# A change to a kernel

A Trainium2 kernel in raw Bass. Each change is traced through the code before it is run; then its result is given, and at the end why.

## The inputs

From the reference program:

~~~python
kernel_name = 'mk_adj_resnorm_d1_adj_r2_b0c785'
_drawn_inputs = setup_inputs
def setup_inputs(seed: int=0):
    np.random.seed(seed)
    _w = jnp.asarray
    def _rec_inputs():
        import jax
        import jax.numpy as jnp
        _gk = jax.random.key(seed)
        x = -0.0005207 + 1.001 * jax.random.normal(jax.random.fold_in(_gk, 1), (4096, 128), jnp.float32)
        _a = jax.random.bernoulli(jax.random.fold_in(_gk, 2), 0.00390625, (4096, 4096))
        _a = jnp.logical_or(_a, jnp.swapaxes(_a, -1, -2))
        _a = jnp.logical_or(_a, jnp.eye(4096, dtype=bool))
        adj = _a.astype(jnp.int32)
        return (x, adj)
    x, adj = _rec_inputs()
    def _L0_gnn_setup():
        import jax, jax.numpy as jnp
        import numpy as np
        N = 4096
        IN_CH = 128
        HID = 128
        NEG_INF = -1000000000.0
        key = jax.random.key(seed)
        ks = jax.random.split(key, 7)
        inlayer = jax.random.normal(ks[0], (N, IN_CH), dtype=jnp.float32)
        adj_mat = jax.random.randint(ks[1], (N, N), 0, 2, dtype=jnp.int32)
        s0 = (6.0 / (IN_CH + HID)) ** 0.5
        s1 = (6.0 / (HID + 1)) ** 0.5
        W = jax.random.uniform(ks[2], (HID, IN_CH), jnp.float32, -s0, s0)
        w1 = jax.random.uniform(ks[3], (1, HID), jnp.float32, -s1, s1)
        b1 = jax.random.uniform(ks[4], (1,), jnp.float32, -s1, s1)
        w2 = jax.random.uniform(ks[5], (1, HID), jnp.float32, -s1, s1)
        b2 = jax.random.uniform(ks[6], (1,), jnp.float32, -s1, s1)
        return {'inlayer': inlayer, 'adj_mat': adj_mat, 'W': W, 'w1': w1, 'b1': b1, 'w2': w2, 'b2': b2}
    _L0_gnn_all = _L0_gnn_setup()
    _L0_gnn_in = {k: v for k, v in _L0_gnn_all.items() if k in ('W', 'w1', 'b1', 'w2', 'b2')}
    del _L0_gnn_all
    return {'x': x, 'adj': adj, 'L0_gnn_W': _L0_gnn_in['W'], 'L0_gnn_w1': _L0_gnn_in['w1'], 'L0_gnn_b1': _L0_gnn_in['b1'], 'L0_gnn_w2': _L0_gnn_in['w2'], 'L0_gnn_b2': _L0_gnn_in['b2']}
def setup_inputs(seed=0):
    import zlib
    import numpy as np
    out = dict(_drawn_inputs(seed))
    spreads = {}
    factors = {}
    for name, (base, spread) in spreads.items():
        noise = np.random.default_rng([zlib.crc32(name.encode()), seed]).standard_normal(out[name].shape)
        drawn = base * np.exp(spread * noise) if base else spread * noise
        out[name] = jnp.asarray(drawn.astype(out[name].dtype))
    for name, factor in factors.items():
        out[name] = (out[name] * factor).astype(out[name].dtype)
    return out
~~~

## The kernel

This version passes the check below. Parts that the changes do not touch are left out, as marked.

~~~python
from contextlib import ExitStack
import concourse.bass as bass
from concourse import mybir
ALU = mybir.AluOpType
ACT = mybir.ActivationFunctionType
F32 = mybir.dt.float32
F16 = mybir.dt.float16
BF16 = mybir.dt.bfloat16
FP8 = mybir.dt.float8e5
I32 = mybir.dt.int32
U32 = mybir.dt.uint32
I8 = mybir.dt.int8
AX_X = mybir.AxisListType.X
P = 128
SQ = 32
# ... lines 16 to 18 left out
SCALE = 64.0
LOW = 2048.0
# ... lines 21 to 23 left out
X_MAX = 510.0
X_MIN = 0.25
# ... lines 26 to 28 left out
def gat_kernel(nc, x, adj, W, w1, b1, w2, b2, out):
    N, D = x.shape
    NT = N // P
    QT = 4
    NQ = NT // QT
    A = P // SQ
    JA = N // A
    NK = JA // SQ
    KB = 4
    NB = NK // KB
    G = P // SQ
    DV = D + 1
    BCH = 4
    CN = NK // BCH
    NXB = NK // KB
    TB = G * JA
    adj_v = adj.rearrange("(t s g) (a c) -> t a s g c", s=SQ, g=G, a=A)
    x_cols = x.rearrange("(a b r k) d -> a r b (k d)", a=A, b=NB, r=SQ)
# ... lines 47 to 49 left out
    with ExitStack() as ctx:
        def sb(name, shape, dt):
            return ctx.enter_context(nc.sbuf_tensor(name, shape, dt))
        def sem(name):
            return ctx.enter_context(nc.semaphore(name))
        nat = sb("nat", [P, QT, TB], I32)
        mn = sb("mn", [P, 2, TB], I8)
        sgn = sb("sgn", [P, QT, TB], I8)
        msk = sb("msk", [P, QT, 2, TB], I8)
        bt = sb("bt", [P, 2, NK * 2 * DV], F16)
# ... lines 60 to 66 stand in the diff
        ybuf = post.rearrange("p s m c d -> p (s m c d)")[:, 0:NK * D].rearrange("p (h n d) -> p h n d", h=BCH, n=CN)
        mn_w = [mn[:, i].bitcast(U32) for i in range(2)]
        sgn_w = [sgn[:, i].bitcast(U32) for i in range(QT)]
        turned = [msk[:, i, 1].bitcast(U32) for i in range(QT)]
        plus_w = [msk[:, i, 0].bitcast(U32) for i in range(QT)]
        mask_f = [[msk[:, i, m].bitcast(FP8).rearrange("p (b i k) -> p b k i", b=NB, k=KB) for m in range(2)]
                  for i in range(QT)]
# ... lines 74 to 87 stand in the diff
        f1s = sb("f1s", [P, A, NK], F32)
        alike = sb("alike", [P, P], F32)
# ... lines 90 to 96 stand in the diff
        rng = sb("rng", [P, 4], F32)
        flag = sb("flag", [P, 1], I32)
        nF2 = sb("nF2", [P, 1], F32)
# ... lines 100 to 105 stand in the diff
        ac = sb("ac", [P, 2, NT], F32)
        xt8 = sb("xt8", [P, NB], F32)
        xt1 = sb("xt1", [P, 1], F32)
        xeps = sb("xeps", [P, DV], F32)
        ntot = sb("ntot", [P, QT, DV], F32)
        rec = sb("rec", [P, QT], F32)
        bns = sb("bns", [P, 2, QT, 6], F32)
        mv = sb("mv", [P, 2, QT, 2], F32)
# ... lines 114 to 118 left out
        rec_l, vpe_l, rstd_l, nmr_l = (own[:, i] for i in range(4))
        gnmax = sb("gnmax", [P, 1], F32)
        gden = sb("gden", [P, 1], F32)
        ps = ctx.enter_context(nc.psum_tensor("ps", [P, 8, 512], F32))
        STAT_BANK = (3, 7)
        FIRST = 2
        F2_PE = (0, 2)
        F2_AT = (FIRST * KB, NK - FIRST * KB)
# ... lines 127 to 133 stand in the diff
        ident_zero = sem("ident_zero")
        same_step = sem("same_step")
        consts_ready = sem("consts_ready")
        pick_ready = sem("pick_ready")
# ... lines 138 to 144 stand in the diff
        w12_ready = sem("w12_ready")
        x_turned = sem("x_turned")
        xT_ready = sem("xT_ready")
        f1_made = sem("f1_made")
        f1s_ready = sem("f1s_ready")
        alike_ready = sem("alike_ready")
# ... lines 151 to 157 stand in the diff
        diag_ready = sem("diag_ready")
        gst_made = sem("gst_made")
        gst_ready = sem("gst_ready")
        nF2_ready = sem("nF2_ready")
        rng_step = sem("rng_step")
        exp_ready = sem("exp_ready")
        cs_ready = [sem(f"cs_ready{m}") for m in range(2)]
        den_hi = [sem(f"den_hi{m}") for m in range(2)]
        den_ready = [sem(f"den_ready{m}") for m in range(2)]
# ... lines 167 to 171 left out
        hi_ready = [sem(f"hi_ready{m}") for m in range(2)]
# ... lines 173 to 217 left out
        def xl_chunk(h):
            return xl.rearrange("p (n d) -> p n d", n=NK)[:, h * CN:(h + 1) * CN, :]
# ... lines 220 to 227 left out
        def load_x(eng, a, h):
            bs = slice(h * NB // BCH, (h + 1) * NB // BCH)
            eng.dma_start(xl[a * SQ:(a + 1) * SQ, :].rearrange("r (b n) -> r b n", b=NB)[:, bs],
                          x_cols[a][:, bs]).then_inc(xl_in[h], 16)
# ... lines 232 to 234 left out
        def store_last(eng, c, w, g):
            eng.dma_start(out_g[NQ - 1, g][:, c:c + w],
                          post[g * SQ:(g + 1) * SQ, 1, 0, c:c + w, 0:D]).then_inc(last_stored, 16)
        @block.sync
        def _(sp):
            def load_near(t, c):
                for a in range(A // 2):
# ... lines 242 to 246 left out
            sp.dma_start(wsb[:, :], W).then_inc(w_in, 16)
            for h in range(BCH):
                for a in range(A // 2):
# ... lines 250 to 255 left out
            with sp.If(go):
# ... lines 257 to 268 left out
                for i, (c, w) in enumerate(((0, 2), (2, 1))):
# ... lines 270 to 278 left out
            with sp.Else():
                for c in range(QT):
                    sp.wait_ge(nat_in[c], 16 * A * (2 if c < AHEAD else 1))
# ... lines 282 to 290 left out
                                         ybt[g * SQ:(g + 1) * SQ, 1, 0, :]).then_inc(g_stored, 16)
                        sp.wait_ge(g_stored, 16 * G * (QT * q + c + 1))
                        apart(sp)
            sp.nop()
        @block.gpsimd
        def _(pool):
            pool.memset(ident[:, :], 0.0).then_inc(ident_zero, 1)
            pool.memset(ones[:, :], 1.0)
# ... lines 299 to 304 stand in the diff
            pool.wait_ge(same_step, 1)
            pool.affine_select(out=same[:, :], in_=same[:, :], compare_op=ALU.is_ge, fill=0.0, base=0,
                               pattern=[[-SQ, A], [0, SQ]], channel_multiplier=1).then_inc(same_step, 1)
# ... lines 308 to 313 stand in the diff
                pool.dma_start(xn[g * SQ:(g + 1) * SQ, :, :], x_g[g]).then_inc(xn_in, 16)
            pool.wait_ge(f1n_ready, G)
            pool.wait_ge(gst_ready, 2)
            pool.tensor_scalar(gsum[:, :], f1n[:, :], gst[:, 0:1], None, ALU.add).then_inc(row_step, 1)
            pool.tensor_scalar(ea[:, 1, :], f1n[:, :], NEG_SLOPE, None, ALU.mult).then_inc(row_step, 1)
            pool.wait_ge(row_step, 2)
            pool.tensor_scalar(mrow[:, :], gsum[:, :], 0.0, NEG_SLOPE, ALU.min, ALU.mult).then_inc(row_step, 1)
            pool.tensor_scalar(ea[:, 0, :], gsum[:, :], 0.0, None, ALU.max).then_inc(row_step, 1)
            pool.wait_ge(row_step, 4)
            pool.tensor_tensor(mrow[:, :], mrow[:, :], ea[:, 0, :], ALU.add).then_inc(row_step, 1)
            pool.wait_ge(row_step, 5)
            pool.tensor_tensor(ea[:, 0, :], gsum[:, :], mrow[:, :], ALU.subtract)
            pool.tensor_tensor(ea[:, 1, :], ea[:, 1, :], mrow[:, :], ALU.subtract).then_inc(ea_ready, 1)
            pool.tensor_tensor(rng[:, 0:1], gst[:, 0:1], gst[:, 1:2], ALU.add).then_inc(rng_step, 1)
            pool.tensor_scalar(rng[:, 1:2], gst[:, 0:1], gst[:, 1:2], None, ALU.max).then_inc(rng_step, 1)
# ... lines 329 to 336 stand in the diff
            pool.wait_ge(rng_step, 8)
            pool.tensor_tensor(rng[:, 0:1], rng[:, 0:1], rng[:, 1:2], ALU.mult).then_inc(rng_step, 1)
            pool.wait_ge(rng_step, 9)
            pool.tensor_scalar(flag[:, :], rng[:, 0:1], rng[:, 2:3], None, ALU.mult).then_inc(flag_ready, 1)
            go = fast(pool)
            with pool.If(go):
                def rows(q, s):
                    pool.wait_ge(mv_ready, q + 1)
                    apart(pool)
                    pool.tensor_scalar(nmr[:, s], mv[:, s, :, 0], -1.0, None, ALU.mult)
                    pool.tensor_scalar(vpe[:, :], mv[:, s, :, 1], EPS, None, ALU.add).then_inc(pool_step, 1)
# ... lines 348 to 350 left out
                    pool.tensor_tensor(nmr[:, s], nmr[:, s], rstd[:, s], ALU.mult).then_inc(rstd_ready, 1)
# ... lines 352 to 362 left out
                for i, (c, w) in enumerate(((0, 2), (2, 1), (3, 1))):
# ... lines 364 to 366 left out
                    if c < QT - 1:
                        pool.tensor_scalar(nmr_l[:, c:c + w], mv[:, 1, c:c + w, 0], -1.0, None,
                                           ALU.mult).then_inc(last_scale_step, 1)
                        pool.wait_ge(last_scale_step, 2 * i + 1)
                        pool.wait_ge(last_rstd_ready, i + 1)
                        pool.tensor_tensor(nmr_l[:, c:c + w], nmr_l[:, c:c + w], rstd_l[:, c:c + w],
                                           ALU.mult).then_inc(last_scale_step, 1)
            with pool.Else():
                with pool.Fori(0, NT) as t:
                    pool.wait_ge(mv_ready, t + 1)
                    apart(pool)
                    pool.tensor_scalar(vpe[:, 0:1], mv[:, 0, 0, 1:2], EPS, None, ALU.add).then_inc(pool_step, 1)
                    pool.wait_ge(pool_step, t + 1)
                    pool.tensor_tensor(rstd[:, 0, 0:1], vpe[:, 0:1], mhalf[:, 0:1], ALU.pow).then_inc(g_rstd, 1)
            pool.nop()
        @block.scalar
# ... lines 383 to 390 stand in the diff
                if h == 1:
                    act.wait_ge(consts_ready, 1)
                    act.activation(ac[:, 0, 0:1], ones[:, 0:1], ACT.Copy)
            def load_far(t, c):
                for a in range(A // 2, A):
                    load_part(act, t, c, a)
            def signs(t, c, between=None):
                for g in range(G):
                    ins = act.activation(sgn[:, c, g * JA:(g + 1) * JA], f2b[:, :], ACT.Sign,
                                         bias=nf1l[:, bass.ds(G * t + g, 1)], scale=-1.0)
                    if g == 1 and between:
                        between()
                ins.then_inc(sign_ready, 1)
            def xT_out(b):
# ... lines 405 to 416 stand in the diff
                act.activation(btv[m][:, :, D], src[:, :], ACT.Copy, scale=SCALE).then_inc(den_hi[m], 1)
            def scale_act(h):
                act.wait_ge(cs_ready[0], 1)
                act.wait_ge(table_ready[1], h + 1)
                for i in range(CN):
                    ins = act.activation(ybuf[:, h, i], xl_chunk(h)[:, i], ACT.Copy,
                                         scale=cs[:, 0, h * CN + i:h * CN + i + 1])
                ins.then_inc(y_act, 1)
            def rows_out():
                act.wait_ge(nf1_made, 2)
                for g in range(G):
                    rows = slice(g * SQ, (g + 1) * SQ)
                    act.activation(f1n[rows, :], ps[rows, 6, 128:256].rearrange("p (t g) -> p t g", g=G)[:, :, g],
                                   ACT.Copy, scale=-1.0).then_inc(f1n_ready, 1)
                act.activation(nf1l[:, FIRST * KB:], ps[:, 6, 128 + FIRST * KB:256], ACT.Copy).then_inc(nf1l_ready, 1)
                act.wait_ge(xsum_made, 1)
                act.activation(xeps[:, 0:D], ps[:, 0, 0:D], ACT.Copy, scale=LOW * TINY / N).then_inc(xeps_ready, 1)
            def split_x(m, h):
                if m == 0 and h < 2:
# ... lines 436 to 441 stand in the diff
                               scale=1.0 / LOW).then_inc(hi_ready[m], 1)
# ... lines 443 to 458 stand in the diff
            signs(0, 0, between=lambda: xT_out(5))
            load_far(3, 3)
            split_x(1, 0)
            xT_out(6)
            act.wait_ge(nF2_ready, 1)
            act.activation(be[:, :], f2l[:, :], ACT.Exp, bias=nF2[:, 0:1]).then_inc(exp_ready, 1)
            scales(0, be)
            split_x(1, 1)
# ... lines 467 to 475 stand in the diff
            act.wait_ge(cast_done, 2)
            load_far(QT + 1, 1)
            scale_act(1)
            split_x(0, 1)
            split_x(0, 2)
            split_x(0, 3)
            act.wait_ge(nf1l_ready, 2)
# ... lines 483 to 490 left out
            act.activation(ac[:, 0, :], ac[:, 0, :], ACT.Copy, scale=0.5).then_inc(rows_ready, 1)
            go = fast(act)
            with act.If(go):
# ... lines 494 to 499 left out
                def evacuate(q, s, c):
# ... lines 501 to 503 left out
                    for m in range(2):
                        ins = act.activation(post[:, s, m, c, :], ps[:, 2 * c + m, 0:2 * DV], ACT.Copy,
                                             scale=ac[:, m, bass.ds(QT * q + c, 1)])
                    ins.then_inc(sums_out, 1)
                def normalise(q, s):
                    act.wait_ge(rstd_ready, q + 1)
                    for c in range(QT):
                        ins = act.activation(ybt[:, s, c, :], ybt[:, s, c, :], ACT.Identity,
                                             bias=nmr[:, s, c:c + 1], scale=rstd[:, s, c:c + 1])
                    ins.then_inc(out_ready, 1)
# ... lines 514 to 537 left out
                def evacuate_minus(c):
                    t = NT - QT + c
                    act.wait_ge(minus_made, t - EARLY + 1)
                    act.activation(post[:, 1, 1, c, :], ps[:, 2 * c + 1, 0:2 * DV], ACT.Copy,
                                   scale=ac[:, 1, t:t + 1]).then_inc(sums_out, 1)
                def normalise_last(i, c, w):
                    act.wait_ge(last_scale_step, 2 * (i + 1))
                    for k in range(c, c + w):
                        rows = post[:, 1, 0, k, 0:D]
                        ins = act.activation(rows, rows, ACT.Identity, bias=nmr_l[:, k:k + 1],
                                             scale=rstd_l[:, k:k + 1])
                    ins.then_inc(last_ready, 1)
# ... lines 550 to 557 left out
                for g in range(G // 2, G):
                    store_last(act, QT - 1, 1, g)
            with act.Else():
                P_nat = sgn[:, :].rearrange("p t n -> p (t n)").bitcast(F32)
                with act.Fori(0, NT) as t:
                    act.wait_ge(g_max_ready, t + 1)
                    act.activation(P_nat, P_nat, ACT.Exp, bias=gnmax[:, 0:1],
                                   accum_out=gden[:, 0:1]).then_inc(g_exp_ready, 1)
# ... lines 566 to 582 stand in the diff
                              ).then_inc(f2b_ready, 1)
            def spread_f1(part, n0, n1, bank, at):
                w = n1 - n0
                dve.wait_ge(f1_made, part + 1)
                dve.scalar_tensor_tensor(out=f1s[:, :, n0:n1],
                                         in0=ps[:, bank, None, at:at + w].to_broadcast([P, A, w]),
                                         scalar=b12[:, 0:1],
                                         in1=same.rearrange("p (a s) -> p a s", a=A)[:, :, 0:1].to_broadcast([P, A, w]),
                                         op0=ALU.add, op1=ALU.mult).then_inc(f1s_ready, 1)
            def stat_max(j, c0, c1):
                w = c1 - c0
                dve.wait_ge(stat_turned, j + 1)
                dve.tensor_reduce(stmax[0:w, j:j + 1], ps[0:w, STAT_BANK[j], P:2 * P], AX_X,
                                  ALU.max).then_inc(stmax_ready, 1)
                dve.wait_ge(stmax_ready, j + 1)
                dve.tensor_scalar(stdiag[0:w, c0:c1], ident[0:w, 0:w], stmax[0:w, j:j + 1], None,
                                  ALU.mult).then_inc(diag_ready, 1)
            def stat_out(j, c0, c1):
                dve.wait_ge(gst_made, j + 1)
                dve.tensor_copy(gst[:, c0:c1], ps[:, STAT_BANK[j], 64 + c0:64 + c1]).then_inc(gst_ready, 1)
                dve.wait_ge(gst_ready, j + 1)
            def scale_x(m, h):
                part = slice(h * CN, (h + 1) * CN)
                dve.tensor_tensor(ybuf[:, h], xl_chunk(h), cs[:, m, part, None].to_broadcast([P, CN, D]),
                                  ALU.mult).then_inc(y_ready[m], 1)
            def low_x(m, h):
                part = slice(h * CN, (h + 1) * CN)
# ... lines 610 to 619 stand in the diff
            def combine(t, c):
                dve.wait_ge(cast_done, t + 1)
                dve.wait_ge(sign_ready, t + 1)
                dve.scalar_tensor_tensor(out=mn_w[c % 2], in0=sgn_w[c], scalar=MINUS, in1=mn_w[c % 2],
                                         op0=ALU.bitwise_xor, op1=ALU.bitwise_and).then_inc(comb_done, 1)
            def turn(t, c):
                dve.wait_ge(comb_done, t + 1)
                if not (isinstance(t, int) and t < QT):
# ... lines 628 to 632 left out
                dve.tensor_scalar(plus_w[c], turned[c], PLUS, 1, ALU.bitwise_and,
                                  ALU.logical_shift_right).then_inc(plus_ready, 1)
            dve.wait_ge(consts_ready, 1)
            dve.tensor_reduce(pick[:, :], ident.rearrange("p (a r) -> p r a", a=A), AX_X,
                              ALU.add).then_inc(pick_ready, 1)
            dve.wait_ge(pick_ready, 1)
            dve.tensor_scalar(alike.rearrange("p (c s) -> p c s", c=A), pick[:, None, :].to_broadcast([P, A, SQ]),
                              -1.0, None, ALU.mult).then_inc(alike_ready, 1)
# ... lines 641 to 665 stand in the diff
            dve.wait_ge(cs_ready[1], 1)
            scale_x(1, 0)
            stat_max(0, 0, 2)
            scale_x(1, 1)
# ... lines 670 to 696 stand in the diff
            plus(0, 0)
            low_x(0, 0)
            plus(1, 1)
            stat_out(1, 2, 4)
            low_x(0, 1)
            low_x(0, 2)
            low_x(0, 3)
            cast(2, 2, 0)
# ... lines 705 to 708 left out
            cast(3, 3, 0)
# ... lines 710 to 714 left out
            with dve.If(go):
                def pair(u, q, h):
                    for t, c in [(2 * u + i, 2 * h + i) for i in range(2)]:
                        cast(t, c, q)
# ... lines 719 to 721 left out
                def moments(q, s):
# ... lines 723 to 726 left out
                    dve.tensor_tensor(post[:, s, 0], post[:, s, 0], post[:, s, 1], ALU.add).then_inc(sums_added, 1)
                    dve.wait_ge(sums_added, q + 1)
                    dve.tensor_tensor(post[:, s, 1, :, 0:DV], post[:, s, 0, :, DV:2 * DV],
                                      xeps[:, None, :].to_broadcast([P, QT, DV]), ALU.add).then_inc(low_lifted, 1)
                    dve.wait_ge(low_lifted, q + 1)
                    dve.scalar_tensor_tensor(out=ntot[:, :, :], in0=post[:, s, 1, :, 0:DV], scalar=1.0 / LOW,
                                             in1=post[:, s, 0, :, 0:DV], op0=ALU.mult,
                                             op1=ALU.add).then_inc(total_ready, 1)
                    dve.wait_ge(total_ready, q + 1)
                    dve.reciprocal(rec[:, :], ntot[:, :, D]).then_inc(rec_ready, 1)
# ... lines 737 to 740 left out
                    for c in range(QT):
                        dve.scalar_tensor_tensor(out=ybt[:, s, c, :], in0=ntot[:, c, 0:D], scalar=rec[:, c:c + 1],
                                                 in1=xn[:, bass.ds(QT * q + c, 1), :].rearrange("p o d -> p (o d)"),
                                                 op0=ALU.mult, op1=ALU.add).then_inc(y_done, 1)
# ... lines 745 to 749 left out
                    for c in range(QT):
                        ins = dve.bn_aggr(mv[:, s, c, :], bns[:, s, c, :])
                    ins.then_inc(mv_ready, 1)
# ... lines 753 to 765 left out
                def step(ins):
                    nonlocal steps
                    steps += 1
                    ins.then_inc(last_step, 1)
                def finish(c, w):
                    total, rows = post[:, s, 1, c:c + w, DV:2 * DV], post[:, s, 0, c:c + w, 0:D]
                    step(dve.scalar_tensor_tensor(out=total, in0=low_part(c, w), scalar=1.0 / LOW,
                                                  in1=post[:, s, 0, c:c + w, 0:DV], op0=ALU.mult, op1=ALU.add))
                    dve.wait_ge(last_step, steps)
                    step(dve.reciprocal(rec_l[:, c:c + w], total[:, :, D]))
                    dve.wait_ge(last_step, steps)
                    for i in range(w):
                        step(dve.scalar_tensor_tensor(out=rows[:, i], in0=total[:, i, 0:D],
                                                      scalar=rec_l[:, c + i:c + i + 1], in1=xn[:, QT * q + c + i, :],
                                                      op0=ALU.mult, op1=ALU.add))
# ... lines 781 to 787 left out
                    dve.tensor_scalar(vpe_l[:, c:c + w], mv[:, s, c:c + w, 1], EPS, None,
                                      ALU.add).then_inc(last_var_ready, 1)
                def low_part(c, w):
                    return post[:, s, 1, c:c + w, 0:DV] if c == 0 else post[:, s, 0, c:c + w, DV:2 * DV]
                def lift(c):
                    dve.wait_ge(sums_out, QT * q + c + 1)
                    low = post[:, s, 1, c, DV:2 * DV]
                    step(dve.tensor_tensor(low, low, xeps[:, :], ALU.add))
                def join(c):
# ... lines 797 to 799 left out
                    step(dve.scalar_tensor_tensor(out=post[:, s, 0, c], in0=ps[:, 2 * c, 0:2 * DV],
                                                  scalar=ac[:, 0, t:t + 1], in1=post[:, s, 1, c], op0=ALU.mult,
                                                  op1=ALU.add))
# ... lines 803 to 806 left out
                step(dve.tensor_tensor(post[:, s, 0, 0:2], post[:, s, 0, 0:2], post[:, s, 1, 0:2], ALU.add))
                dve.wait_ge(last_step, steps)
                step(dve.tensor_tensor(post[:, s, 1, 0:2, 0:DV], post[:, s, 0, 0:2, DV:2 * DV],
                                       xeps[:, None, :].to_broadcast([P, 2, DV]), ALU.add))
# ... lines 811 to 819 left out
                rows = post[:, s, 0, QT - 1, 0:D]
                dve.tensor_scalar(rows, rows, mv[:, s, QT - 1, 0:1], rstd_l[:, QT - 1:QT], ALU.subtract,
                                  ALU.mult).then_inc(tile_ready, 1)
            with dve.Else():
                f2r = bt[:, 0].bitcast(F32)[:, 0:N]
                z = bt[:, 1].bitcast(F32)[:, 0:N]
# ... lines 826 to 829 left out
                for j in range(2 * A):
                    dve.wait_ge(g_f2_made, j + 1)
                    dve.tensor_copy(f2r[:, j * 512:(j + 1) * 512].rearrange("p (t g s) -> p t g s", g=G, s=SQ),
                                    ps[:, j % 2, :].rearrange("p (t s g) -> p t g s", g=G, s=SQ)).then_inc(g_f2_ready, 1)
                dve.wait_ge(g_f2_ready, 2 * A)
                dve.wait_ge(xn_in, 16 * G)
                STEPS = 7
                with dve.Fori(0, NT) as t:
                    dve.tensor_scalar(z, f2r, f1n[:, bass.ds(t, 1)], None, ALU.add).then_inc(g_step, 1)
                    dve.wait_ge(g_step, STEPS * t + 1)
                    dve.scalar_tensor_tensor(out=z, in0=z, scalar=NEG_SLOPE, in1=z, op0=ALU.mult,
# ... lines 841 to 846 left out
                    dve.scalar_tensor_tensor(out=s_nat, in0=s_nat, scalar=NEG_INF, in1=z, op0=ALU.mult,
                                             op1=ALU.add).then_inc(g_step, 1)
                    dve.wait_ge(g_step, STEPS * t + 4)
                    dve.tensor_reduce(gnmax[:, 0:1], s_nat, AX_X, ALU.max, negate=True).then_inc(g_max_ready, 1)
                    for j in range(NXB):
                        dve.wait_ge(g_turned, NXB * t + j + 1)
                        dve.tensor_copy(pT[:, j * 512:(j + 1) * 512], ps[:, j % 2, :]).then_inc(g_pt_ready, 1)
# ... lines 854 to 856 left out
                    dve.scalar_tensor_tensor(out=ybt[:, 0, 0, :], in0=ps[:, 2, 0:D], scalar=rec[:, 0:1],
                                             in1=xn[:, bass.ds(t, 1), :].rearrange("p o d -> p (o d)"),
                                             op0=ALU.mult, op1=ALU.add).then_inc(g_step, 1)
# ... lines 860 to 866 left out
                    dve.tensor_scalar(ybt[:, 1, 0, :], ybt[:, 0, 0, :], mv[:, 0, 0, 0:1], rstd[:, 0, 0:1],
                                      ALU.subtract, ALU.mult).then_inc(g_out_ready, 1)
            dve.nop()
        @block.tensor
        def _(pe):
            def turn_stats(j, c0, c1):
                pe.wait_ge(stat_ready, j + 1)
                pe.transpose(ps[0:c1 - c0, STAT_BANK[j], P:2 * P], stat[:, c0:c1],
                             ident[:, :]).then_inc(stat_turned, 1)
            def widen_stats(j, c0, c1):
                pe.wait_ge(diag_ready, j + 1)
                pe.matmul(ps[:, STAT_BANK[j], 64 + c0:64 + c1], ones[0:c1 - c0, :], stdiag[0:c1 - c0, c0:c1],
                          start=True, stop=True).then_inc(gst_made, 1)
            def turn_x(b):
                pe.wait_ge(xl_in[b // 2], 16 * A)
                if b >= 2:
                    pe.wait_ge(xT_ready, b - 1)
                for k in range(KB):
                    n = b * KB + k
                    ins = pe.transpose(ps[:, 4 + b % 2, k * P:(k + 1) * P], xl[:, n * D:(n + 1) * D], ident[:, :])
                ins.then_inc(x_turned, 1)
            def f1_columns(b):
                pe.wait_ge(xT_ready, b + 1)
                bank, n0, apart_by = (0, 0, F2_AT[0]) if b < FIRST else (7, FIRST * KB, F2_AT[1])
                for k in range(KB):
                    n = b * KB + k
                    if b in F2_PE:
                        to, v = ps[:, bank, n - n0:n - n0 + apart_by + 1:apart_by], vsb[:, D:D + 2]
# ... lines 895 to 901 stand in the diff
            pe.wait_ge(consts_ready, 1)
            pe.wait_ge(w12_in, 32)
            pe.transpose(ps[:, 7, 256:258], wrow[:, :], ident[0:2, 0:2]).then_inc(w12_made, 1)
# ... lines 905 to 913 stand in the diff
            f1_columns(0)
# ... lines 915 to 920 stand in the diff
            pe.matmul(ps[:, 6, 384:384 + FIRST * KB], alike[:, :], f1s[:, 0, 0:FIRST * KB], start=True,
                      stop=True).then_inc(nf1_made, 1)
# ... lines 923 to 930 stand in the diff
            turn_x(7)
            f1_columns(6)
            f1_columns(7)
            def edge_sums(c, m, n0=0, n1=NK):
                for n in range(n0, n1):
                    ins = pe.matmul(ps[:, 2 * c + m, 0:2 * DV], mask_f[c][m][:, n // KB, n % KB, :], btv[m][:, n, :],
                                    start=(n == 0), stop=(n == NK - 1))
                return ins
# ... lines 939 to 944 stand in the diff
                    ins = chunk_sums(t, 0, h)
                    if h == BCH - 1:
                        ins.then_inc(sums_made, 1)
            pe.wait_ge(turn_done, 1)
# ... lines 949 to 954 stand in the diff
                      stop=True).then_inc(nf1_made, 1)
            pe.wait_ge(xt1_ready, 1)
# ... lines 957 to 962 stand in the diff
            pe.wait_ge(turn_done, 2)
            edge_sums(1, 1, 0, NK // 2)
            widen_stats(1, 2, 4)
            edge_sums(1, 1, NK // 2, NK)
            pe.wait_ge(den_ready[0], 1)
            pe.wait_ge(xeps_ready, 1)
            for h in range(BCH):
# ... lines 970 to 973 left out
            for h in range(BCH):
# ... lines 975 to 979 left out
            for h in range(BCH):
# ... lines 981 to 994 left out
            with pe.Else():
                P_nat = sgn[:, :].rearrange("p t n -> p (t n)").bitcast(F32)
                pT = msk[:, 0:2].rearrange("p t m n -> p (t m n)").bitcast(F32)
                for j in range(2 * A):
# ... lines 999 to 1001 left out
                    pe.matmul(ps[:, j % 2, :], ident[:, a * SQ:a * SQ + 1].to_broadcast([P, P]),
                              f2b[:, half * 512:(half + 1) * 512], start=True, stop=True).then_inc(g_f2_made, 1)
                pe.wait_ge(g_f2_ready, 2 * A)
                pe.wait_ge(xn_in, 16 * G)
                with pe.Fori(0, NT) as t:
                    pe.wait_ge(g_exp_ready, t + 1)
                    for j in range(NXB):
                        if j >= 2:
                            pe.wait_ge(g_pt_ready, NXB * t + j - 1)
                        for k in range(KB):
                            n = j * KB + k
                            ins = pe.transpose(ps[:, j % 2, k * P:(k + 1) * P], P_nat[:, n * P:(n + 1) * P], ident[:, :])
                        ins.then_inc(g_turned, 1)
                    pe.wait_ge(g_pt_ready, NXB * t + NXB)
                    for n in range(NK):
                        ins = pe.matmul(ps[:, 2, 0:D], pT[:, n * P:(n + 1) * P], xn[:, n, :],
                                        start=(n == 0), stop=(n == NK - 1))
                    ins.then_inc(g_sum_made, 1)
# ... lines 1020 to 1035 left out
~~~

## The check

Each version is built for the chip and then run in the instruction-level simulator with its race detector on. The run must end, and the outputs must be finite and agree with the reference within bounds. A version can fail by a data race, a semaphore race, a deadlock, NaN or inf, wrong values, a read of memory that it has not written, or a refusal by the build. The simulator fills memory that was never written with NaN and refuses most reads of bytes that still belong to an earlier tile.

## Change 1, to the kernel above

~~~diff
--- before.py
+++ after.py
@@ -60,7 +60,7 @@
         post = sb("post", [P, 2, 2, QT, 2 * DV], F32)
         xn = sb("xn", [P, NT, D], F32)
         ybt = sb("ybt", [P, 2, QT, D], F32)
-        junk = sb("junk", [P, CN * D], BF16)
+        junk = sb("junk", [P, KB * D], BF16)
         xl = msk[:, 2:4].rearrange("p t m n -> p (t m n)").bitcast(F32)
         xT = xn.rearrange("p t d -> p (t d)")
         xv = sgn[:, :].rearrange("p t n -> p (t n)").bitcast(F32)
@@ -74,14 +74,13 @@
         btv = [bt[:, m].rearrange("p (n d) -> p n d", n=NK) for m in range(2)]
         wsb = sb("wsb", [P, D], F32)
         w12 = sb("w12", [P, 2], F32)
-        brow = sb("brow", [1, 2], F32)
-        vsb = sb("vsb", [P, D + 4], F32)
-        b12 = vsb[:, D + 2:D + 4]
+        brow = sb("brow", [2, 1], F32)
+        b12 = sb("b12", [P, 1], F32)
+        vsb = sb("vsb", [P, D + 2], F32)
         ident = sb("ident", [P, P], F32)
         ones = sb("ones", [P, P], F32)
         same = sb("same", [P, P], F32)
         pick = sb("pick", [P, SQ], F32)
-        f2raw = sb("f2raw", [P, NK], F32)
         f2l = sb("f2l", [P, NK], F32)
         f2b = sb("f2b", [P, JA], F32)
         wrow = sb("wrow", [2, P], F32)
@@ -90,7 +89,6 @@
         nf1l = sb("nf1l", [P, A * NK], F32)
         f1n = sb("f1n", [P, NT], F32)
         stat = sb("stat", [P, 4], F32)
-        squares = sb("squares", [P, BCH], F32)
         stmax = sb("stmax", [2, 2], F32)
         stdiag = sb("stdiag", [2, 4], F32)
         gst = sb("gst", [P, 4], F32)
@@ -100,6 +98,7 @@
         be = sb("be", [P, NK], F32)
         de = sb("de", [P, NK], F32)
         cs = sb("cs", [P, 2, NK], F32)
+        dlow = sb("dlow", [P, 2, NK], F32)
         gsum = sb("gsum", [P, NT], F32)
         mrow = sb("mrow", [P, NT], F32)
         ea = sb("ea", [P, 2, NT], F32)
@@ -127,7 +126,13 @@
         w_in = sem("w_in")
         w12_in = sem("w12_in")
         brow_in = sem("brow_in")
+        b12_made = sem("b12_made")
+        b12_ready = sem("b12_ready")
         f2_made = sem("f2_made")
+        f2l_act = sem("f2l_act")
+        gram_made = sem("gram_made")
+        den_step = sem("den_step")
+        y1_act = sem("y1_act")
         xl_in = [sem(f"xl_in{i}") for i in range(BCH)]
         xn_in = sem("xn_in")
         nat_in = [sem(f"nat_in{i}") for i in range(QT)]
@@ -138,7 +143,6 @@
         v_made = sem("v_made")
         vsb_ready = sem("vsb_ready")
         xv_ready = sem("xv_ready")
-        f2raw_ready = sem("f2raw_ready")
         f2l_ready = sem("f2l_ready")
         f2b_ready = sem("f2b_ready")
         w12_made = sem("w12_made")
@@ -151,7 +155,6 @@
         nf1_made = sem("nf1_made")
         nf1l_ready = sem("nf1l_ready")
         f1n_ready = sem("f1n_ready")
-        squares_ready = sem("squares_ready")
         stat_ready = sem("stat_ready")
         stat_turned = sem("stat_turned")
         stmax_ready = sem("stmax_ready")
@@ -299,6 +302,8 @@
             pool.wait_ge(ident_zero, 1)
             pool.affine_select(out=ident[:, :], in_=ident[:, :], compare_op=ALU.not_equal, fill=1.0,
                                base=0, pattern=[[-1, P]], channel_multiplier=1).then_inc(consts_ready, 1)
+            pool.dma_start(brow[0:1, :], b1.partition_broadcast(1)).then_inc(brow_in, 16)
+            pool.dma_start(brow[1:2, :], b2.partition_broadcast(1)).then_inc(brow_in, 16)
             pool.memset(same[:, :], 1.0).then_inc(same_step, 1)
             pool.memset(mhalf[:, :], -0.5)
             pool.memset(xeps[:, D:DV], LOW * TINY)
@@ -308,6 +313,12 @@
             pool.wait_ge(same_step, 2)
             pool.affine_select(out=same[:, :], in_=same[:, :], compare_op=ALU.is_ge, fill=0.0, base=SQ - 1,
                                pattern=[[SQ, A], [0, SQ]], channel_multiplier=-1).then_inc(consts_ready, 1)
+            for i, m in enumerate((1, 0)):
+                pool.wait_ge(den_hi[m], 1)
+                pool.tensor_scalar(dlow[:, m], btv[m][:, :, D], -LOW, None, ALU.mult).then_inc(den_step, 1)
+                pool.wait_ge(den_step, i + 1)
+                pool.wait_ge(cs_ready[m], 1)
+                pool.tensor_tensor(btv[m][:, :, DV + D], dlow[:, m], cs[:, m, :], ALU.add).then_inc(den_ready[m], 1)
             pool.wait_ge(f1_made, 2)
             pool.wait_ge(cast_done, 2)
             for g in range(G):
@@ -329,8 +340,8 @@
             pool.wait_ge(rng_step, 2)
             pool.tensor_tensor(rng[:, 1:2], rng[:, 1:2], gst[:, 2:3], ALU.add).then_inc(rng_step, 1)
             pool.tensor_scalar(rng[:, 0:1], rng[:, 0:1], F2_SPAN, None, ALU.is_le).then_inc(rng_step, 1)
-            pool.tensor_scalar(rng[:, 2:3], gst[:, 3:4], X_MAX ** 2, None, ALU.is_le).then_inc(rng_step, 1)
-            pool.tensor_scalar(rng[:, 3:4], gst[:, 3:4], X_MIN ** 2 * NK * D, None, ALU.is_ge).then_inc(rng_step, 1)
+            pool.tensor_scalar(rng[:, 2:3], gst[:, 3:4], (SCALE * X_MAX) ** 2, None, ALU.is_le).then_inc(rng_step, 1)
+            pool.tensor_scalar(rng[:, 3:4], gst[:, 3:4], (SCALE * X_MIN) ** 2 * N, None, ALU.is_ge).then_inc(rng_step, 1)
             pool.wait_ge(rng_step, 6)
             pool.tensor_scalar(rng[:, 1:2], rng[:, 1:2], F_ABS, None, ALU.is_le).then_inc(rng_step, 1)
             pool.tensor_tensor(rng[:, 2:3], rng[:, 2:3], rng[:, 3:4], ALU.mult).then_inc(rng_step, 1)
@@ -383,8 +394,6 @@
         def _(act):
             act.dma_start(wrow[0:1, :], w1).then_inc(w12_in, 16)
             act.dma_start(wrow[1:2, :], w2).then_inc(w12_in, 16)
-            act.dma_start(brow[:, 0:1], b1.partition_broadcast(1)).then_inc(brow_in, 16)
-            act.dma_start(brow[:, 1:2], b2.partition_broadcast(1)).then_inc(brow_in, 16)
             for h in range(BCH):
                 for a in range(A // 2, A):
                     load_x(act, a, h)
@@ -405,12 +414,23 @@
                 act.wait_ge(x_turned, b + 1)
                 act.activation(xT[:, b * 512:(b + 1) * 512], ps[:, 4 + b % 2, :], ACT.Copy,
                                accum_out=xt8[:, b:b + 1]).then_inc(xT_ready, 1)
-            def square(h):
-                act.wait_ge(xl_in[h], 16 * A)
-                if h:
-                    act.wait_ge(squares_ready, h)
-                act.activation(junk[:, :], xl[:, h * CN * D:(h + 1) * CN * D], ACT.Square,
-                               accum_out=squares[:, h:h + 1]).then_inc(squares_ready, 1)
+            def f2_copy(i):
+                b = F2_PE[i]
+                bank, at = (0, F2_AT[0] + b * KB) if b < FIRST else (7, F2_AT[1] + (b - FIRST) * KB)
+                act.wait_ge(f2_made, i + 1)
+                act.activation(f2l[:, b * KB:(b + 1) * KB], ps[:, bank, at:at + KB], ACT.Copy).then_inc(f2l_act, 1)
+            def f2_sums(n0, n1):
+                act.wait_ge(xv_ready, 3)
+                for n in range(n0, n1):
+                    ins = act.activation(junk[:, (n - n0) * D:(n - n0 + 1) * D], xv[:, n * D:(n + 1) * D], ACT.Copy,
+                                         accum_out=f2l[:, n:n + 1])
+                ins.then_inc(f2l_act, 1)
+            def scale_first(n0, n1):
+                act.wait_ge(cs_ready[1], 1)
+                for n in range(n0, n1):
+                    h, i = n // CN, n % CN
+                    ins = act.activation(ybuf[:, h, i], xl_chunk(h)[:, i], ACT.Copy, scale=cs[:, 1, n:n + 1])
+                ins.then_inc(y1_act, 1)
             def scales(m, src):
                 act.wait_ge(exp_ready, 2 - m)
                 act.activation(cs[:, m, :], src[:, :], ACT.Copy, scale=SCALE * LOW).then_inc(cs_ready[m], 1)
@@ -436,6 +456,8 @@
                     act.wait_ge(y_act, h + 1)
                 elif m == 0:
                     act.wait_ge(y_ready[0], h - 1)
+                elif h == BCH - 1:
+                    act.wait_ge(y1_act, 2)
                 else:
                     act.wait_ge(y_ready[1], h + 1)
                 act.activation(btv[m][:, h * CN:(h + 1) * CN, 0:D], ybuf[:, h], ACT.Copy,
@@ -443,16 +465,20 @@
             xT_out(0)
             load_far(0, 0)
             xT_out(1)
-            square(0)
+            f2_copy(0)
             load_far(1, 1)
             xT_out(2)
-            square(1)
+            f2_sums(2 * CN, 2 * CN + KB)
+            f2_copy(1)
             load_far(2, 2)
-            xT_out(3)
+            act.wait_ge(b12_made, 1)
+            act.activation(b12[:, :], ps[:, 6, D + 2:D + 3], ACT.Copy).then_inc(b12_ready, 1)
             act.wait_ge(f2l_ready, 4)
+            act.wait_ge(f2l_act, 3)
             act.activation(de[:, :], f2l[:, :], ACT.Exp, scale=NEG_SLOPE).then_inc(exp_ready, 1)
             scales(1, de)
-            square(2)
+            xT_out(3)
+            scale_first(3 * CN, 3 * CN + KB)
             xT_out(4)
             act.wait_ge(f2b_ready, 1)
             act.wait_ge(nf1l_ready, 1)
@@ -467,9 +493,9 @@
             act.wait_ge(cast_done, 1)
             load_far(QT, 0)
             xT_out(7)
+            scale_first(3 * CN + KB, NK)
             split_x(1, 2)
             signs(1, 1, between=lambda: split_x(1, 3))
-            square(3)
             rows_out()
             scale_act(0)
             split_x(0, 0)
@@ -566,17 +592,16 @@
             act.nop()
         @block.vector
         def _(dve):
-            def f2_products(i, n0, n1):
+            def f2_products(i, n0, n1, s0=None):
                 w = n1 - n0
+                s0 = n0 if s0 is None else s0
                 dve.wait_ge(xl_in[n0 // CN], 16 * A)
                 dve.tensor_tensor(xv.rearrange("p (n d) -> p n d", n=NK)[:, n0:n1, :],
                                   xl.rearrange("p (n d) -> p n d", n=NK)[:, n0:n1, :],
                                   vsb[:, None, 0:D].to_broadcast([P, w, D]), ALU.mult).then_inc(xv_ready, 1)
                 dve.wait_ge(xv_ready, i + 1)
-                dve.tensor_reduce(f2raw[:, n0:n1], xv.rearrange("p (n d) -> p n d", n=NK)[:, n0:n1, :], AX_X,
-                                  ALU.add).then_inc(f2raw_ready, 1)
-            def f2_biased(src, n0, n1):
-                dve.tensor_scalar(f2l[:, n0:n1], src, b12[:, 1:2], None, ALU.add).then_inc(f2l_ready, 1)
+                dve.tensor_reduce(f2l[:, s0:n1], xv.rearrange("p (n d) -> p n d", n=NK)[:, s0:n1, :], AX_X,
+                                  ALU.add).then_inc(f2l_ready, 1)
             def f2_rows():
                 dve.transpose(f2b.rearrange("p (b r k) -> p b k r", r=SQ, k=KB),
                               f2l.rearrange("p (b k o) -> p b k o", k=KB, o=1).to_broadcast([P, NB, KB, SQ])
@@ -610,10 +635,6 @@
                 dve.wait_ge(hi_ready[m], h + 1)
                 dve.scalar_tensor_tensor(out=btv[m][:, part, DV:DV + D], in0=btv[m][:, part, 0:D], scalar=-LOW,
                                          in1=ybuf[:, h], op0=ALU.mult, op1=ALU.add).then_inc(table_ready[m], 1)
-            def low_den(m):
-                dve.wait_ge(den_hi[m], 1)
-                dve.scalar_tensor_tensor(out=btv[m][:, :, DV + D], in0=btv[m][:, :, D], scalar=-LOW, in1=cs[:, m, :],
-                                         op0=ALU.mult, op1=ALU.add).then_inc(den_ready[m], 1)
             def cast(t, c, q):
                 dve.wait_ge(nat_in[c], 16 * A * (q + 1))
                 dve.tensor_scalar(mn[:, c % 2], nat[:, c], 0, EDGE, ALU.is_gt, ALU.mult).then_inc(cast_done, 1)
@@ -641,25 +662,19 @@
             dve.wait_ge(w12_made, 1)
             dve.tensor_copy(w12[:, :], ps[:, 7, 256:258]).then_inc(w12_ready, 1)
             dve.wait_ge(v_made, 1)
-            dve.tensor_copy(vsb[:, :], ps[:, 6, 0:D + 4]).then_inc(vsb_ready, 1)
+            dve.tensor_copy(vsb[:, :], ps[:, 6, 0:D + 2]).then_inc(vsb_ready, 1)
             dve.wait_ge(vsb_ready, 1)
             f2_products(0, KB, 2 * KB)
             f2_products(1, 3 * KB, 4 * KB)
-            f2_products(2, 2 * CN, 3 * CN)
-            dve.wait_ge(f1_made, 1)
-            f2_biased(ps[:, 0, F2_AT[0]:F2_AT[0] + KB], 0, KB)
-            dve.wait_ge(f2raw_ready, 1)
-            f2_biased(f2raw[:, KB:2 * KB], KB, 2 * KB)
-            dve.wait_ge(consts_ready, 2)
-            spread_f1(0, 0, FIRST * KB, 0, 0)
+            f2_products(2, 2 * CN, 3 * CN, 2 * CN + KB)
             f2_products(3, 3 * CN, 4 * CN)
-            dve.wait_ge(f2_made, 1)
-            f2_biased(ps[:, 7, F2_AT[1]:F2_AT[1] + KB], 2 * KB, 3 * KB)
-            dve.wait_ge(f2raw_ready, 4)
-            f2_biased(f2raw[:, 3 * KB:], 3 * KB, NK)
             dve.wait_ge(f2l_ready, 4)
+            dve.wait_ge(f2l_act, 3)
             dve.tensor_reduce(stat[:, 0:1], f2l[:, :], AX_X, ALU.max)
             dve.tensor_reduce(stat[:, 1:2], f2l[:, :], AX_X, ALU.min, negate=True).then_inc(stat_ready, 1)
+            dve.wait_ge(consts_ready, 2)
+            dve.wait_ge(b12_ready, 1)
+            spread_f1(0, 0, FIRST * KB, 0, 0)
             f2_rows()
             dve.wait_ge(nf1_made, 1)
             dve.tensor_copy(nf1l[:, 0:FIRST * KB], ps[:, 6, 384:384 + FIRST * KB]).then_inc(nf1l_ready, 1)
@@ -670,27 +685,24 @@
             stat_out(0, 0, 2)
             dve.tensor_scalar(nF2[:, :], gst[:, 0:1], -1.0, None, ALU.mult).then_inc(nF2_ready, 1)
             cast(0, 0, 0)
-            low_den(1)
             combine(0, 0)
             low_x(1, 0)
             turn(0, 0)
             scale_x(1, 2)
             low_x(1, 1)
-            scale_x(1, 3)
             low_x(1, 2)
             spread_f1(1, FIRST * KB, NK, 7, 0)
             dve.wait_ge(xT_ready, NB)
             dve.tensor_reduce(xt1[:, :], xt8[:, :], AX_X, ALU.add).then_inc(xt1_ready, 1)
+            cast(1, 1, 0)
             low_x(1, 3)
-            cast(1, 1, 0)
             combine(1, 1)
             dve.wait_ge(f1n_ready, G)
             dve.tensor_reduce(stat[:, 2:3], f1n[:, :], AX_X, ALU.max, apply_absolute_value=True)
-            dve.wait_ge(squares_ready, BCH)
-            dve.tensor_reduce(stat[:, 3:4], squares[:, :], AX_X, ALU.add).then_inc(stat_ready, 1)
+            dve.wait_ge(gram_made, 1)
+            dve.tensor_reduce(stat[:, 3:4], ps[:, 4, 0:D], AX_X, ALU.max).then_inc(stat_ready, 1)
             turn(1, 1)
             dve.wait_ge(cs_ready[0], 1)
-            low_den(0)
             scale_x(0, 2)
             stat_max(1, 2, 4)
             scale_x(0, 3)
@@ -895,7 +907,7 @@
                     else:
                         to, v = ps[:, bank, n - n0:n - n0 + 1], vsb[:, D:D + 1]
                     ins = pe.matmul(to, xT[:, n * P:(n + 1) * P], v, start=True, stop=True)
-                if b == F2_PE[-1]:
+                if b in F2_PE:
                     ins.then_inc(f2_made, 1)
                 if b in (FIRST - 1, NB - 1):
                     ins.then_inc(f1_made, 1)
@@ -905,9 +917,7 @@
             pe.wait_ge(w12_ready, 1)
             pe.wait_ge(w_in, 16)
             pe.matmul(ps[:, 6, 0:D], w12[:, 1:2].to_broadcast([P, P]), wsb[:, :], start=True, stop=True)
-            pe.matmul(ps[:, 6, D:D + 2], wsb[:, :], w12[:, :], start=True, stop=True)
-            pe.wait_ge(brow_in, 32)
-            pe.matmul(ps[:, 6, D + 2:D + 4], ones[0:1, :], brow[:, :], start=True, stop=True).then_inc(v_made, 1)
+            pe.matmul(ps[:, 6, D:D + 2], wsb[:, :], w12[:, :], start=True, stop=True).then_inc(v_made, 1)
             turn_x(0)
             turn_x(1)
             pe.wait_ge(vsb_ready, 1)
@@ -915,6 +925,8 @@
             turn_x(2)
             f1_columns(1)
             f1_columns(2)
+            pe.wait_ge(brow_in, 32)
+            pe.matmul(ps[:, 6, D + 2:D + 3], ones[0:2, :], brow[:, :], start=True, stop=True).then_inc(b12_made, 1)
             turn_x(3)
             pe.wait_ge(alike_ready, 1)
             pe.wait_ge(f1s_ready, 1)
@@ -923,8 +935,8 @@
             turn_x(4)
             turn_stats(0, 0, 2)
             f1_columns(3)
+            turn_x(5)
             widen_stats(0, 0, 2)
-            turn_x(5)
             f1_columns(4)
             turn_x(6)
             f1_columns(5)
@@ -939,6 +951,12 @@
             def chunk_sums(t, m, h):
                 pe.wait_ge(table_ready[m], h + 1)
                 return edge_sums(t, m, h * CN, (h + 1) * CN)
+            def gram(h):
+                pe.wait_ge(hi_ready[1], h + 1)
+                for n in range(h * CN, (h + 1) * CN):
+                    ins = pe.matmul(ps[:, 4, 0:D], btv[1][:, n, 0:D], btv[1][:, n, 0:D], start=(n == 0),
+                                    stop=(n == NK - 1))
+                return ins
             def plus_sums(h, tiles):
                 for t in tiles:
                     pe.wait_ge(plus_ready, t + 1)
@@ -949,6 +967,8 @@
             pe.wait_ge(den_ready[1], 1)
             chunk_sums(0, 1, 0)
             chunk_sums(0, 1, 1)
+            gram(0)
+            gram(1)
             pe.wait_ge(f1s_ready, 2)
             pe.wait_ge(nf1l_ready, 1)
             pe.matmul(ps[:, 6, 128:256], alike[:, :], f1s.rearrange("p a n -> p (a n)"), start=True,
@@ -957,6 +977,8 @@
             pe.matmul(ps[:, 0, 0:D], xt1[:, 0:1].to_broadcast([P, P]), ident[:, :], start=True,
                       stop=True).then_inc(xsum_made, 1)
             chunk_sums(0, 1, 2)
+            gram(2)
+            gram(3).then_inc(gram_made, 1)
             chunk_sums(0, 1, 3)
             turn_stats(1, 2, 4)
             pe.wait_ge(gst_ready, 1)
~~~

### Trace

1. The hunks in order.
 - `junk` shrinks to `KB * D` = 512 BF16.
 - `brow` becomes [2,1], `b12` its own tile [P,1], `vsb` D+2 wide; `f2raw` and `squares` go, `dlow` arrives.
 - New semaphores: `b12_made`, `b12_ready`, `f2l_act`, `gram_made`, `den_step`, `y1_act`. Gone: `f2raw_ready`, `squares_ready`.
 - Pool loads `brow`, builds the low denominator column of `btv`, and tests new thresholds on `gst[:, 3:4]`.
 - Act gets `f2_copy` (banks 0 and 7), `f2_sums`, the `b12` copy (bank 6) and `scale_first`; `square` goes.
 - Act's `split_x` gets a wait for h = 3, m = 1.
 - Vector: `f2_products` reduces from `s0` straight into `f2l`; `f2_biased`, `low_den` and `scale_x(1, 3)` go; `stat[:, 3:4]` reads bank 4.
 - Tensor: `f2_made` increments at b = 0 and b = 2; the bias matmul moves; `turn_x(5)` and `widen_stats(0, 0, 2)` swap; `gram` is added in bank 4.

2. Is every column of `f2l` written? NK = 32, KB = 4, CN = 8. Vector reduces 4:8, 12:16, 20:24 (`s0 = 2 * CN + KB`) and 24:32. Act copies 0:4 and 8:12 and accumulates 16:20 in `f2_sums(2 * CN, 2 * CN + KB)`. The union is 0:32. `junk` is indexed up to 4*128 = 512, its exact size. `f2_sums` waits `xv_ready` 3, the product over 16:24. Readers wait `f2l_ready` 4 and `f2l_act` 3, so no column is missing.

3. Bias arithmetic. `ones[0:2, :]` as stationary [2,128] and `brow` [2,1] give [128,1] = b1 + b2. The f1 side takes the sum and f2 takes none; f1 + f2 is unchanged. `brow_in` reaches 32 from two DMAs, and the wait asks for 32. `ones` is set on Pool ahead of the operation that raises `consts_ready`. Values agree.

4. Bank 6. The first two matmuls write columns 0:130; Vector copies them and raises `vsb_ready`, for which Tensor waits before going on. The bias matmul writes column 130; Act reads it after `b12_made`. The next bank 6 write, columns 384:392, waits `f1s_ready` 1, and `spread_f1(0, ...)` comes behind `dve.wait_ge(b12_ready, 1)`. That chain orders these accesses.

5. Bank 7. `f1_columns(2)` has n0 = 8, apart 24, so n = 8..11 writes columns 0..3 and 24..27. `f2_copy(1)` computes at = 24 + 0 and waits `f2_made` 2. The next write to bank 7 is `f1_columns(3)`. In front of it Tensor runs `turn_stats(0, 0, 2)`, which waits `stat_ready` 1, and Vector raises that only after `dve.wait_ge(f2l_act, 3)`, Act's third increment, the one on `f2_copy(1)`. Ordered.

6. Bank 0. `f1_columns(0)` has n0 = 0, apart 8: n = 0..3 writes columns 0..3 and 8..11, and the last matmul now raises `f2_made` to 1. `f2_copy(0)` has bank 0, at = 8, and reads `ps[:, 0, 8:12]` after `f2_made` 1. What does Tensor do next? `turn_x(2)` writes bank 4, waiting `xl_in[1]` and `xT_ready` 1. Then `f1_columns(1)` writes columns 4..7 of bank 0 after `pe.wait_ge(xT_ready, b + 1)`, that is `xT_ready` >= 2.
 Who raises `xT_ready` to 2? `xT_out(1)`, which stands before `f2_copy(0)` on Act:
 `xT_out(1)` / `f2_copy(0)` / `load_far(1, 1)` / `xT_out(2)`.
 So the increment that releases `f1_columns(1)` comes before Act's read of bank 0. The read raises only `f2l_act` 1, which Tensor never awaits here. The first wait on Tensor that covers the read is `f1s_ready` 1 in front of the bank 6 matmul, after `f1_columns(1)` and `f1_columns(2)`.

7. Does anything else separate the pair? The bytes are disjoint (4..7 against 8..11), but the bank and all four quadrants are shared. The Trainium skill's PSUM page says a TensorE write and a ScalarE read on one bank and quadrant collide even at disjoint columns, and that the guard must go by bank. Timing does not help by necessity: after `xT_ready` 2 both engines can be free at once. If `xl_in[1]` is late, the read may finish first, but that is a DMA arrival, not an order.
 The old text had no such pair: bank 0 was read after `f1_made` 1, raised at the end of `f1_columns(1)`, with no further early write there. The kernel also keeps `pe.wait_ge(nf1l_ready, 1)` before writing bank 6 columns 128:256, although the earlier reader used 384:392; that wait has a purpose by bank.

8. Chunk 3 of `ybuf` for m = 1. `scale_first(24, 28)` and `scale_first(28, 32)` raise `y1_act` to 2; `split_x(1, 3)` waits 2. `low_x(1, 3)` waits `hi_ready[1]` 4, after both. Vector's `scale_x(0, 3)` rewrites it after that. Act's reads of `xl` chunk 3 lie behind `f2l_ready` 4, which lies behind Vector's wait on `xl_in[3]`. Closed.

9. Pool denominators. `den_hi[1]` and `cs_ready[1]`, then `den_hi[0]` and `cs_ready[0]`, come from Act's `scales`; their chains run through Vector and Tensor and none waits for later Pool work. `dlow` is fp32 in SBUF, with `den_step` 1 and 2 between write and read. No cycle appears.

10. `gram`. Bank 4 was last read by `xT_out(6)`; `f1_columns(6)` waits `xT_ready` 7 before Tensor gets there. Chunks 0..3 accumulate in order from `start=(n == 0)` to n = 31, and Vector reads after `gram_made`. Its diagonal for x near unit size is about 4096 * 4096 = 1.7e7 times the squared exponential scale, between (64*0.25)^2 * 4096 = 1.05e6 and (64*510)^2 = 1.07e9. Later sums into bank 4 are partly left out.

11. Weighing. Values, coverage and waits for progress hold in the printed lines. The open place is bank 0: Act's `f2_copy(0)` against Tensor's `f1_columns(1)`, two engines in one PSUM bank with no semaphore between them, released by nearly the same event. The forecast is a bank conflict reported as a data race early in the run. The remaining doubt is whether disjoint columns escape the detector.

Verdict before the run: it fails with a data race (chance of passing: 17 in 100).

### Result

The version failed with a data race.

~~~text
PsumBankConflict: PSUM bank conflict (core 0): PE WRITE(ps) and the earlier Activation READ(ps) both use PSUM bank 0, partitions 0-31, and nothing orders them: the earlier instruction is Activation instruction #16 and engine PE is only synchronized with Activation instructions through #15.
Prior Instruction I-712 : ACT Activation wait:S[f2_made]>=1 out=[dt.float32@f2l_set:[[32, 128], [1, 4]]] in=[dt.float32@ps_set+8:[[4096, 128], [1, 4]], 0, 1, 0] func=ActivationFunctionType.Copy  update:S[f2l_act]++1
Current Instruction I-2312 :  PE Matmult wait:S[xT_ready]>=2 out=[dt.float32@ps_set+4:[[4096, 128], [1, 1]]] in=[dt.float32@vsb_set+128:[[130, 128], [1, 1]], dt.float32@xn_set+512:[[4096, 128], [1, 128]]] start_tensor_calc=True stop_tensor_calc=True tile_size=(128, 128) tile_position=(0, 0) 
~~~

## Trying a fix

Step 6 found this fault: the message's PE write at `ps_set+4`, released by `xT_ready` 2, is `f1_columns(1)`, and Activation instruction #16 reading `ps_set+8` is `f2_copy(0)`. Tensor must wait for that read's own increment, `f2l_act` 1, before writing bank 0 again.

~~~diff
--- before.py
+++ after.py
@@ -924,4 +924,5 @@
             f1_columns(0)
             turn_x(2)
+            pe.wait_ge(f2l_act, 1)
             f1_columns(1)
             f1_columns(2)
~~~

The first `f2l_act` increment comes from `f2_copy(0)`, so the wait orders its bank 0 read before `f1_columns(1)`. That copy needs only `f2_made` 1, already issued by `f1_columns(0)`, so no cycle forms. Later `f2l_act` increments come from the same engine after the counted one. Bank 7 is covered by `stat_ready` 1. The remaining risk is a hidden second fault in the moved denominators, `scale_first` or `gram`, including their left-out consumers. Chance of passing: 82 in 100.

The patched version passed the check.

The run confirms that `pe.wait_ge(f2l_act, 1)` cures the conflict and hid no second fault in the simulator; the patched version was not run on a chip. It keeps the change whole, giving up the overlap of that read with `f1_columns(1)`. By the code, `f2_copy(0)` in front of `xT_out(1)` would also order it. In the forecast, "needs only `f2_made` 1" leaves out the queue: the copy also stands behind `xT_out(1)`, whose increment `f1_columns(1)` awaits anyway.

## Why change 1 failed

The deciding rule is on the Trainium skill's PSUM page: two engines need an order per bank and quadrant, even where the columns are disjoint. Before the change Vector read these columns after `f1_made` 1, raised by the last matmul of `f1_columns(1)`, so the early bank 0 writes were complete.

A chip would be harmed if the two accesses overlap: that page reports `PSUM_COLLISION` with wrong read data. No chip run is shown.

The trace in hindsight. The forecast was right. Steps 6 and 7 decided it, with the right pair and the right missing order.

Step 6 is false in one clause: "The first wait on Tensor that covers the read is `f1s_ready` 1". `f1_columns(2)` waits for `xT_ready` 3, raised by `xT_out(2)`, which follows `f2_copy(0)` on Act's in-order queue. That earlier wait already covers the read, but it still comes after the unguarded writes of `f1_columns(1)`, columns 4..7.

The result settles the doubt in step 11: disjoint columns do not escape the detector. Step 10 rested partly on later bank 4 sums that are left out. The patched version keeps `gram`, so the simulator accepts it there. The trace named no second fault, and the run of the patched version showed none.

To carry over. When a PSUM read moves to another engine or to an earlier semaphore, list the other engines' next accesses to the same bank and quadrant, at any column. Check that a wait at or before each on its queue holds it until the read is complete, or that the read waits until that access is complete.
